# A change to a kernel

A Trainium2 kernel in raw Bass for eight cores. Each change is traced through the code before it is run; then its result is given, and at the end why.

## The inputs

From the reference program:

~~~python
kernel_name = 'mk_seq_preln_d1_jaxref_1024_7fe36c'
def setup_inputs(seed: int = 0):
    np.random.seed(seed)
    _w = jnp.asarray
    def _L0_attn_setup():
        import jax, jax.numpy as jnp
        import numpy as np
        C_EXP = 8.0
        key = jax.random.key(seed)
        k1, k2, k3, k4 = jax.random.split(key, 4)
        B, T, D = (8, 4096, 1024)
        x = jax.random.normal(k1, (B, T, D), dtype=jnp.float32)
        W_r = jax.random.normal(k2, (D, D), dtype=jnp.float32) * (1.0 / np.sqrt(D))
        W_i = jax.random.normal(k3, (D, D), dtype=jnp.float32) * (1.0 / np.sqrt(D))
        lambd = jax.random.normal(k4, (D,), dtype=jnp.float32)
        return {'x': x, 'W_r': W_r, 'W_i': W_i, 'lambd': lambd}
    _L0_attn_in = _L0_attn_setup()
    def _L0_ffn_setup():
        import jax, jax.numpy as jnp
        import numpy as np
        EPS = 1e-06
        LN_EPS = 1e-05
        def _absmean_core(W):
            gamma = jnp.mean(jnp.abs(W)) + EPS
            Ws = W / gamma
            Wq = jnp.sign(Ws) * jnp.minimum(jnp.round(jnp.abs(Ws)), 1.0)
            return (Wq, gamma)
        @jax.custom_vjp
        def absmean(W):
            return _absmean_core(W)[0]
        def _absmean_fwd(W):
            Wq, gamma = _absmean_core(W)
            return (Wq, gamma)
        def _absmean_bwd(gamma, g):
            return (g / gamma,)
        absmean.defvjp(_absmean_fwd, _absmean_bwd)
        def layernorm(x, w, b, eps=LN_EPS):
            mu = jnp.mean(x, axis=-1, keepdims=True)
            var = jnp.mean((x - mu) ** 2, axis=-1, keepdims=True)
            return (x - mu) * jax.lax.rsqrt(var + eps) * w + b
        key = jax.random.key(seed)
        k1, k2, k3 = jax.random.split(key, 3)
        d, h = (1024, 4096)
        B, T = (8, 2048)
        return {'x': jax.random.normal(k1, (B, T, d), jnp.float32), 'W_fc': jax.random.normal(k2, (h, d), jnp.float32), 'ln_w': jnp.ones((h,), jnp.float32), 'ln_b': jnp.zeros((h,), jnp.float32), 'W_proj': jax.random.normal(k3, (d, h), jnp.float32)}
    _L0_ffn_in = _L0_ffn_setup()
    _d = {
        "L0_attn_x": _L0_attn_in["x"],
        "L0_attn_W_r": _L0_attn_in["W_r"],
        "L0_attn_W_i": _L0_attn_in["W_i"],
        "L0_attn_lambd": _L0_attn_in["lambd"],
        "L0_ffn_W_fc": _L0_ffn_in["W_fc"],
        "L0_ffn_ln_w": _L0_ffn_in["ln_w"],
        "L0_ffn_ln_b": _L0_ffn_in["ln_b"],
        "L0_ffn_W_proj": _L0_ffn_in["W_proj"],
    }
    _x0 = _d["L0_attn_x"]
    _d["L0_attn_x"] = jax.random.normal(jax.random.fold_in(jax.random.key(seed), 1), (16, 2048, 1024), dtype=_x0.dtype)
    del _x0
    return _d
~~~

## The kernel

This version passes the check below.

~~~python
import numpy as np
import ml_dtypes
from contextlib import ExitStack
import concourse.bass as bass
import concourse.mybir as mybir
from concourse.bass_utils import run_bass_kernel_spmd
F32 = mybir.dt.float32
BF16 = mybir.dt.bfloat16
FP8 = mybir.dt.float8e4
I8 = mybir.dt.int8
AF = mybir.ActivationFunctionType
ALU = mybir.AluOpType
D = 1024
ND = 8
H = 4096
NH = 32
T = 512
NSUP = 8
EPS = 1e-5
QEPS = 1e-6
ENGS = ("sync", "tensor", "vector", "scalar", "gpsimd")
SEM_OF = {"tensor": "pe", "vector": "v", "scalar": "s", "gpsimd": "g"}
class Prog:
    def __init__(self, nc, es):
        self.nc = nc
        self.es = es
        self.queue = {e: [] for e in ENGS}
        self.handle = {}
        self.count = {}
        self.seen = {e: {} for e in ENGS}
        for name in SEM_OF.values():
            self.sem(name)
    def sem(self, name):
        self.handle[name] = self.es.enter_context(self.nc.semaphore(name))
        self.count[name] = 0
    def op(self, eng, fn):
        name = SEM_OF[eng]
        self.count[name] += 1
        h = self.handle[name]
        self.queue[eng].append(lambda E, fn=fn, h=h: fn(E).then_inc(h, 1))
        return (name, self.count[name])
    def quiet(self, eng, fn):
        self.queue[eng].append(fn)
    def dma(self, out, in_, name, eng="sync"):
        if name not in self.handle:
            self.sem(name)
        self.count[name] += 16
        h = self.handle[name]
        self.queue[eng].append(lambda E, o=out, i=in_, h=h: E.dma_start(o, i).then_inc(h, 16))
        return (name, self.count[name])
    def wait(self, eng, *toks):
        for tok in toks:
            if tok is None:
                continue
            name, v = tok
            assert 0 < v <= self.count[name], (name, v)
            if self.seen[eng].get(name, 0) >= v:
                continue
            self.seen[eng][name] = v
            h = self.handle[name]
            self.queue[eng].append(lambda E, h=h, v=v: E.wait_ge(h, v))
def build_nc():
    nc = bass.Bass("TRN2", target_bir_lowering=False, detect_race_conditions=True)
    es = ExitStack()
    p = Prog(nc, es)
    Xd = nc.dram_tensor("x", [NSUP, 128, ND * T], F32, kind="ExternalInput")
    WR = nc.dram_tensor("wr", [ND, 128, D], F32, kind="ExternalInput")
    WI = nc.dram_tensor("wi", [ND, 128, D], F32, kind="ExternalInput")
    WFC = nc.dram_tensor("wfc", [NH, 128, D], F32, kind="ExternalInput")
    WP = nc.dram_tensor("wp", [NH, 128, D], F32, kind="ExternalInput")
    LAM = nc.dram_tensor("lam", [128, ND], F32, kind="ExternalInput")
    LNW = nc.dram_tensor("lnw", [128, NH], F32, kind="ExternalInput")
    LNB = nc.dram_tensor("lnb", [128, NH], F32, kind="ExternalInput")
    Yd = nc.dram_tensor("y", [NSUP, 128, ND * T], F32, kind="ExternalOutput")
    sb = lambda name, shape, dt: es.enter_context(nc.sbuf_tensor(name, shape, dt))
    wr_q = sb("wr_q", [128, ND * D], BF16)
    wi_q = sb("wi_q", [128, ND * D], BF16)
    wfc_f = sb("wfc_f", [128, 8 * D], F32)
    wp_f = sb("wp_f", [128, 8 * D], F32)
    g_f = sb("g_f", [128, 8 * D], F32)
    xb = [sb("xb0", [128, ND * T], F32), sb("xb1", [128, ND * T], F32)]
    ln_f = [sb("ln0", [128, 2 * D], F32), sb("ln1", [128, 2 * D], F32)]
    t_a = sb("t_a", [128, 2 * T], F32)
    t_q = sb("t_q", [128, 2 * T], F32)
    rs_t = sb("rs_t", [128, T], F32)
    mb_t = sb("mb_t", [128, T], F32)
    r3_t = sb("r3_t", [128, 2 * T], F32)
    stx = sb("stx", [128, 2 * T], BF16)
    stq = sb("stq", [128, 2 * T], BF16)
    gsq_f = sb("gsq_f", [128, D], F32)
    tmp = sb("tmp", [128, 2 * T], F32)
    qi = sb("qi", [128, 2 * D], I8)
    ones_bf = sb("ones_bf", [128, 128], BF16)
    ones_f = sb("ones_f", [128, 128], F32)
    lam_pp = sb("lam_pp", [128, ND], F32)
    lnmc = sb("lnmc", [128, ND], F32)
    lnw_pp = sb("lnw_pp", [128, NH], F32)
    lnb_pp = sb("lnb_pp", [128, NH], F32)
    lnwb = sb("lnwb", [128, NH * 4], BF16)
    cw = sb("cw", [128, ND * 4], F32)
    cws = sb("cws", [128, ND * 2], F32)
    carry = sb("carry", [128, ND], F32)
    acc = sb("acc", [128, 2 * NH], F32)
    thr = sb("thr", [128, 4], F32)
    cst = sb("cst", [128, 2], F32)
    gp = es.enter_context(nc.psum_tensor("gp", [128, 4 * T], F32))
    yp = es.enter_context(nc.psum_tensor("yp", [128, 2 * T], F32))
    pY = [yp[:, 0:T], yp[:, T:2 * T]]
    pS = es.enter_context(nc.psum_tensor("pS", [128, T], F32))
    pQ = es.enter_context(nc.psum_tensor("pQ", [128, T], F32))
    wfc_q = wfc_f[:, :].bitcast(FP8)
    wp_q = wp_f[:, :].bitcast(FP8)
    gsq = gsq_f[:, :].bitcast(BF16)
    rs3_t = r3_t[:, 0:T]
    rm3_t = r3_t[:, T:2 * T]
    g_sb = g_f[:, :].bitcast(BF16)
    ln = [ln_f[0][:, :].bitcast(BF16), ln_f[1][:, :].bitcast(BF16)]
    ch = lambda buf, c: buf[:, c * T:(c + 1) * T]
    bank = lambda b: gp[:, b * T:(b + 1) * T]
    regions = {"F": wfc_f, "P": wp_f, "G": g_f, "X": xb[1], "A": ln_f[0], "L": ln_f[1], "Q": gsq_f, "R": r3_t}
    def place(name):
        n = int(name[1])
        return regions[name[0]][:, n * D:(n + 1) * D]
    pool_free = [[], [], [], []]
    y_free = [[], []]
    s_free = [[], []]
    x_tok = {}
    def load_x(k, c):
        x_tok[(k, c)] = p.dma(ch(xb[k % 2], c), Xd[k, :, c * T:(c + 1) * T], f"d_x{k % 2}{c}")
    def load_x_pair(k, c):
        tk = p.dma(xb[k % 2][:, c * T:(c + 2) * T], Xd[k, :, c * T:(c + 2) * T], f"d_x{k % 2}{c}")
        x_tok[(k, c)] = x_tok[(k, c + 1)] = tk
    for c in range(0, ND, 2):
        load_x_pair(0, c)
    t_lam = p.dma(lam_pp[:, :], LAM[:, :], "d_lam")
    t_lnw = p.dma(lnw_pp[:, :], LNW[:, :], "d_lnw")
    t_lnb = p.dma(lnb_pp[:, :], LNB[:, :], "d_lnb")
    wcast = {}
    p.wait("gpsimd", x_tok[(0, 2)])
    for e in range(ND):
        for key, dst, src in (("r", wr_q, WR), ("i", wi_q, WI)):
            wcast[(key, e)] = p.dma(dst[:, e * D:(e + 1) * D], src[e, :, :], f"d_w{key}{e}", "gpsimd")
    FC_PLACE = ("F0 G0 Q0 P0 F1 P1 P2 X0 F2 P3 X1 P4 F3 G1 X2 P5 "
                "F4 X3 P6 P7 F5 G2 L0 G3 F6 L1 R0 G4 F7 G5 G6 G7").split()
    fc_tile = {}
    p.wait("sync", wcast[("i", 4)])
    for h in range(NH):
        fc_tile[h] = p.dma(place(FC_PLACE[h]), WFC[h, :, :], "d_" + FC_PLACE[h])
    p.op("vector", lambda E: E.memset(cst[:, 0:1], EPS))
    p.op("vector", lambda E: E.memset(ones_bf[:, :], 1.0))
    tok_ones = p.op("vector", lambda E: E.memset(ones_f[:, :], 1.0 / 32))
    p.wait("vector", t_lnw, t_lnb)
    lnwb_v = lnwb[:, :].rearrange("p (c four) -> p c four", four=4)
    for j, src in ((0, lnw_pp), (2, lnb_pp)):
        tk = p.op("vector", lambda E, j=j, s=src: E.tensor_copy(lnwb_v[:, :, j], s[:, :]))
        p.wait("vector", tk)
        tok_lnwb = p.op("vector", lambda E, j=j, s=src: E.tensor_tensor(
            lnwb_v[:, :, j + 1], s[:, :], lnwb_v[:, :, j], ALU.subtract))
    p.wait("scalar", t_lam, tok_ones)
    tk = p.op("scalar", lambda E: E.activation(lnmc[:, :], lam_pp[:, :], AF.Exp, scale=-1.0))
    p.wait("scalar", tk)
    tk = p.op("scalar", lambda E: E.activation(lnmc[:, :], lnmc[:, :], AF.Ln, bias=1.0))
    p.wait("scalar", tk)
    tok_clam = p.op("scalar", lambda E: E.activation(lnmc[:, :], lnmc[:, :], AF.Ln, scale=8.0))
    st_use = [None, None]
    st_n = 0
    def stat_prep(k, c, x_ready, copy_on="scalar"):
        nonlocal st_n
        sl = st_n % 2
        st_n += 1
        buf = xb[k % 2]
        p.wait(copy_on, x_ready, st_use[sl])
        if copy_on == "vector":
            t1 = p.op("vector", lambda E: E.tensor_copy(ch(stx, sl), ch(buf, c)))
        else:
            t1 = p.op("scalar", lambda E: E.activation(ch(stx, sl), ch(buf, c), AF.Copy))
        p.wait("scalar", x_ready, st_use[sl])
        t2 = p.op("scalar", lambda E: E.activation(ch(stq, sl), ch(buf, c), AF.Square))
        return sl, t1, t2
    def stat_mm(prep, c, bS, bQ, free):
        sl, t1, t2 = prep
        p.wait("tensor", t1, t2, tok_ones)
        if c == 0:
            p.wait("tensor", *free[0], *free[1])
        p.quiet("tensor", lambda E: E.matmul(bS[:, :], ones_bf[:, :], ch(stx, sl), start=(c == 0), stop=(c == ND - 1)))
        st_use[sl] = p.op("tensor", lambda E: E.matmul(bQ[:, :], ones_bf[:, :], ch(stq, sl), start=(c == 0), stop=(c == ND - 1)))
        return st_use[sl]
    def rows_var(tok_stat, bS, bQ, free, n, RS, MB, old):
        p.wait("scalar", tok_stat, *old)
        p.op("scalar", lambda E: E.activation(MB[:, :], bS[:, :], AF.Copy, scale=-1.0 / n))
        ts = p.op("scalar", lambda E: E.activation(RS[:, :], bS[:, :], AF.Square, scale=1.0 / n))
        free[0] = [ts]
        p.wait("vector", tok_stat, ts)
        tv = p.op("vector", lambda E: E.scalar_tensor_tensor(RS[:, :], bQ[:, :], 1.0 / n, RS[:, :], ALU.mult, ALU.subtract))
        free[1] = [tv]
        return tv
    def rows_rs(tv, RS):
        p.wait("scalar", tv)
        tk = p.op("scalar", lambda E: E.activation(RS[:, :], RS[:, :], AF.Ln, bias=cst[:, 0:1]))
        p.wait("scalar", tk)
        return p.op("scalar", lambda E: E.activation(RS[:, :], RS[:, :], AF.Exp, scale=-0.5))
    def rows_a(tok_stat, bS, bQ, free, n, RS, MB, old):
        return rows_rs(rows_var(tok_stat, bS, bQ, free, n, RS, MB, old), RS)
    def table_for(func):
        p.quiet("scalar", lambda E: E.activation(cst[:, 1:2], cst[:, 0:1], func))
    def rows_b(tok_rs, RS, MB):
        p.wait("vector", tok_rs)
        tk = p.op("vector", lambda E: E.tensor_tensor(MB[:, :], MB[:, :], RS[:, :], ALU.mult))
        p.wait("vector", tk)
        return tk
    ln_tok = {}
    applied = []
    tmp_n = 0
    def tmp_slot():
        nonlocal tmp_n
        tmp_n += 1
        return tmp[:, (tmp_n % 2) * T:(tmp_n % 2 + 1) * T]
    def apply_ln(k, c, key):
        buf, out, tt = xb[k % 2], ln[k % 2], tmp_slot()
        p.wait("vector", x_tok[(k, c)])
        tk = p.op("vector", lambda E: E.tensor_tensor(tt, ch(buf, c), rs_t[:, :], ALU.mult))
        p.wait("vector", tk)
        tk = p.op("vector", lambda E: E.tensor_tensor(ch(out, c), tt, mb_t[:, :], ALU.add))
        ln_tok[(k, key, c)] = tk
        applied[:] = [tk]
        return tk
    mm_tok, a_tok, q_tok, l3_tok, qm_tok, e5_tok, x1_tok, scan_tok = {}, {}, {}, {}, {}, {}, {}, {}
    def gates_mm(k, e):
        q = e % 2
        p.wait("tensor", wcast[("i", e)])
        for half, wq in ((0, wr_q), (1, wi_q)):
            b = 2 * q + half
            p.wait("tensor", *pool_free[b])
            for d in range(ND):
                p.wait("tensor", ln_tok[(k, 1, d)])
                fn = lambda E, d=d, b=b, wq=wq: E.matmul(
                    bank(b), wq[:, e * D + d * 128:e * D + (d + 1) * 128], ch(ln[k % 2], d),
                    start=(d == 0), stop=(d == ND - 1))
                if half == 1 and d == ND - 1:
                    mm_tok[(k, e)] = p.op("tensor", fn)
                else:
                    p.quiet("tensor", fn)
    def gates_act_1(k, e):
        q = e % 2
        pair = gp[:, 2 * q * T:(2 * q + 2) * T]
        p.wait("scalar", mm_tok[(k, e)])
        return p.op("scalar", lambda E: E.activation(pair, pair, AF.Exp, scale=-1.0))
    def gates_act_2(k, e, tk):
        q = e % 2
        pair = gp[:, 2 * q * T:(2 * q + 2) * T]
        p.wait("scalar", tk)
        tk = p.op("scalar", lambda E: E.activation(pair, pair, AF.Ln, bias=1.0))
        p.wait("scalar", tk, tok_clam)
        if (k, e) in prev2:
            p.wait("scalar", scan_tok[prev2[(k, e)]])
        tk = p.op("scalar", lambda E: E.activation(ch(t_a, q), bank(2 * q), AF.Exp, scale=-1.0, bias=lnmc[:, e:e + 1]))
        pool_free[2 * q] = [tk]
        p.wait("scalar", tk)
        a_tok[(k, e)] = p.op("scalar", lambda E: E.activation(ch(t_a, q), ch(t_a, q), AF.Exp, scale=-1.0))
    def gates_q(k, e):
        q = e % 2
        p.wait("vector", a_tok[(k, e)])
        if (k, e) in prev2:
            p.wait("vector", x1_tok[prev2[(k, e)]])
        q_tok[(k, e)] = p.op("vector", lambda E: E.scalar_tensor_tensor(
            ch(t_q, q), ch(t_a, q), -1.0, ch(t_a, q), ALU.mult, ALU.mult))
    def gates_l3(k, e):
        q = e % 2
        p.wait("scalar", q_tok[(k, e)])
        l3_tok[(k, e)] = p.op("scalar", lambda E: E.activation(ch(t_q, q), ch(t_q, q), AF.Ln, bias=1.0))
    def gates_qm(k, e):
        q = e % 2
        p.wait("vector", l3_tok[(k, e)], mm_tok[(k, e)])
        qm_tok[(k, e)] = p.op("vector", lambda E: E.scalar_tensor_tensor(
            ch(t_q, q), ch(t_q, q), 0.5, bank(2 * q + 1), ALU.mult, ALU.subtract))
        pool_free[2 * q + 1] = [qm_tok[(k, e)]]
    def gates_e5(k, e):
        q = e % 2
        p.wait("scalar", qm_tok[(k, e)])
        e5_tok[(k, e)] = p.op("scalar", lambda E: E.activation(ch(t_q, q), ch(t_q, q), AF.Exp))
    def gates_scan(k, e):
        q = e % 2
        p.wait("vector", e5_tok[(k, e)])
        tk = p.op("vector", lambda E: E.tensor_tensor(ch(t_q, q), ch(t_q, q), ch(ln[k % 2], e), ALU.mult))
        p.wait("vector", tk)
        init = 0.0 if k % 4 == 0 else carry[:, e:e + 1]
        scan_tok[(k, e)] = p.op("vector", lambda E: E.tensor_tensor_scan(
            ch(t_q, q), ch(t_a, q), ch(t_q, q), init, ALU.mult, ALU.add))
    def gates_x1(k, e):
        q = e % 2
        buf = xb[k % 2]
        p.wait("vector", scan_tok[(k, e)])
        p.op("vector", lambda E: E.tensor_copy(carry[:, e:e + 1], t_q[:, q * T + T - 1:q * T + T]))
        x1_tok[(k, e)] = p.op("vector", lambda E: E.tensor_tensor(ch(buf, e), ch(buf, e), ch(t_q, q), ALU.add))
    order = [(k, e) for k in range(NSUP) for e in range(ND)]
    prev2 = {order[i]: order[i - 2] for i in range(2, len(order))}
    def gate_step(k, e, prep2, pe_fill=None, mid=None, copy_on="scalar"):
        gates_mm(k, e)
        if pe_fill:
            pe_fill()
        t1 = gates_act_1(k, e)
        if mid:
            mid()
        if e >= 1:
            gates_e5(k, e - 1)
        gates_act_2(k, e, t1)
        if e >= 1:
            gates_scan(k, e - 1)
        gates_q(k, e)
        if e >= 1:
            gates_x1(k, e - 1)
        if e >= 2:
            prep2[e - 2] = stat_prep(k, e - 2, x1_tok[(k, e - 2)], copy_on)
        gates_l3(k, e)
        gates_qm(k, e)
        if e >= 3:
            stat_mm(prep2[e - 3], e - 3, pS, pQ, s_free)
    def gate_tail(k, prep2, copy_on="scalar"):
        gates_e5(k, 7)
        prep2[6] = stat_prep(k, 6, x1_tok[(k, 6)], copy_on)
        gates_scan(k, 7)
        gates_x1(k, 7)
        prep2[7] = stat_prep(k, 7, x1_tok[(k, 7)], copy_on)
    def tail_stat(prep2, c):
        return stat_mm(prep2[c], c, pS, pQ, s_free)
    fc_tok, gelu_tok, gs_tok, sc_tok, st3_tok = {}, {}, {}, {}, {}
    wfc_ready = {}
    pend_tok = {}
    gsq_use = [None, None, None, None]
    gsq_first = []
    def fc_group(k, h):
        p.wait("tensor", wfc_ready.get(h) if k == 0 else None, *pool_free[h % 4])
        for d in range(ND):
            p.wait("tensor", ln_tok[(k, 2, d)])
            fn = lambda E, d=d: E.matmul(
                bank(h % 4), wfc_q[:, h * D + d * 128:h * D + (d + 1) * 128], ch(ln[k % 2], d),
                start=(d == 0), stop=(d == ND - 1))
            if d == ND - 1:
                fc_tok[(k, h)] = p.op("tensor", fn)
            else:
                p.quiet("tensor", fn)
    def gelu(k, h):
        p.wait("scalar", fc_tok[(k, h)], pend_tok.get((k - 1, ND - 1)))
        gelu_tok[(k, h)] = p.op("scalar", lambda E: E.activation(ch(g_sb, h), bank(h % 4), AF.Gelu))
        pool_free[h % 4] = [gelu_tok[(k, h)]]
    def gsquare(k, h):
        sl = h % 4
        p.wait("vector", gelu_tok[(k, h)], gsq_use[sl], *gsq_first)
        gs_tok[(k, h)] = p.op("vector", lambda E: E.tensor_tensor(ch(gsq, sl), ch(g_sb, h), ch(g_sb, h), ALU.mult))
    def stat3(k, b):
        p.wait("tensor", gs_tok[(k, 4 * b + 3)])
        if b == 0:
            p.wait("tensor", *s_free[0], *s_free[1])
        for out, src in ((pS, lambda j: ch(g_sb, 4 * b + j)), (pQ, lambda j: ch(gsq, j))):
            for j in range(4):
                fn = lambda E, out=out, j=j, m=src(j): E.matmul(
                    out[32 * j:32 * j + 32, :], ones_bf[:, 0:32], m, start=(b == 0), stop=(b == NH // 4 - 1))
                if out is pQ and j == 3:
                    tk = p.op("tensor", fn)
                else:
                    p.quiet("tensor", fn)
        for j in range(4):
            gsq_use[j] = tk
            st3_tok[(k, 4 * b + j)] = tk
    def sums3_out(k, old):
        p.wait("scalar", st3_tok[(k, NH - 1)], *old)
        ts = p.op("scalar", lambda E: E.activation(rs3_t[:, :], pS[:, :], AF.Copy))
        p.wait("vector", st3_tok[(k, NH - 1)], *old)
        tv = p.op("vector", lambda E: E.tensor_copy(rm3_t[:, :], pQ[:, :]))
        return ts, tv
    def sums3_mm(toks):
        p.wait("tensor", *toks)
        p.quiet("tensor", lambda E: E.matmul(pS[:, :], ones_f[:, :], rs3_t[:, :], start=True, stop=True))
        return p.op("tensor", lambda E: E.matmul(pQ[:, :], ones_f[:, :], rm3_t[:, :], start=True, stop=True))
    def rows3(tok):
        rs3 = rows_a(tok, pS, pQ, s_free, H, rs3_t, rm3_t, [])
        rows_b(rs3, rs3_t, rm3_t)
    def gscale(k, h):
        p.wait("vector", st3_tok[(k, h)])
        sc_tok[(k, h)] = p.op("vector", lambda E: E.tensor_scalar_mul(ch(g_sb, h), ch(g_sb, h), lnw_pp[:, h:h + 1]))
    def apply_halves(k, key):
        out = []
        for c in range(ND):
            st = {}
            def first(c=c, st=st):
                st["tt"] = tmp_slot()
                p.wait("vector", x_tok[(k, c)], *ln_first.get((k, c // 4), []))
                st["tk"] = p.op("vector", lambda E: E.tensor_tensor(st["tt"], ch(xb[k % 2], c), rs_t[:, :], ALU.mult))
            def second(c=c, st=st):
                p.wait("vector", st["tk"])
                tk = p.op("vector", lambda E: E.tensor_tensor(ch(ln[k % 2], c), st["tt"], mb_t[:, :], ALU.add))
                ln_tok[(k, key, c)] = tk
                applied[:] = [tk]
            out += [first, second]
        return out
    ln_first = {}
    PREP_AT = {0: 0, 1: 1, 3: 2, 4: 3, 6: 4, 7: 5, 9: 6, 10: 7}
    def feed(k, ln1_next, before_gelu=None, late=0):
        prep1 = {}
        rows1 = var1 = None
        fill = []
        for h in range(NH):
            if h == 0:
                table_for(AF.Gelu)
            fc_group(k, h)
            if h >= 4 and h % 4 == 0:
                stat3(k, h // 4 - 1)
            if before_gelu:
                before_gelu(h)
            gelu(k, h)
            gsquare(k, h)
            if h >= 4:
                gscale(k, h - 4)
            if ln1_next is not None:
                n = h - late
                if n in PREP_AT:
                    c = PREP_AT[n]
                    prep1[c] = stat_prep(ln1_next, c, x_tok[(ln1_next, c)])
                if n - 2 in PREP_AT:
                    c = PREP_AT[n - 2]
                    tok_st1 = stat_mm(prep1[c], c, pY[0], pY[1], y_free)
                if n == 13:
                    var1 = rows_var(tok_st1, pY[0], pY[1], y_free, D, rs_t, mb_t, applied)
                if n == 15:
                    rows1 = rows_rs(var1, rs_t)
                if n == 16:
                    rows_b(rows1, rs_t, mb_t)
                    fill = apply_halves(ln1_next, 1)
                for _ in range(-(-len(fill) // (NH - h))):
                    fill.pop(0)()
        assert not fill
    def feed_rest(k):
        stat3(k, NH // 4 - 1)
        for h in range(NH - 4, NH):
            gscale(k, h)
    y_tok, evac_tok, store_tok, cw_tok = {}, {}, {}, {}
    wp_ready = {}
    def y_part(k, d, kh0, kh1):
        b = d % 2
        if kh0 == 0:
            p.wait("tensor", *y_free[b])
            if k == 0:
                p.wait("tensor", *[wp_ready[i] for i in range(4 * d, 4 * d + 4)])
        for kh in range(kh0, kh1):
            p.wait("tensor", sc_tok[(k, kh)])
            fn = lambda E, kh=kh: E.matmul(
                pY[b][:, :], wp_q[:, (d * NH + kh) * 128:(d * NH + kh + 1) * 128], ch(g_sb, kh),
                start=(kh == 0), stop=(kh == NH - 1))
            if kh == NH - 1:
                y_tok[(k, d)] = p.op("tensor", fn)
                pend_tok[(k, d)] = y_tok[(k, d)]
            else:
                p.quiet("tensor", fn)
    def y_group(k, d):
        y_part(k, d, 0, NH)
    def evac(k, d):
        b = d % 2
        buf, tt = xb[k % 2], tmp_slot()
        p.wait("vector", y_tok[(k, d)])
        tk = p.op("vector", lambda E: E.tensor_tensor(tt, pY[b][:, :], rs3_t[:, :], ALU.mult))
        y_free[b] = [tk]
        p.wait("vector", tk, cw_tok[d])
        tk = p.op("vector", lambda E: E.scalar_tensor_tensor(tt, rm3_t[:, :], cws[:, 2 * d:2 * d + 1], tt, ALU.mult, ALU.add))
        p.wait("vector", tk)
        evac_tok[(k, d)] = p.op("vector", lambda E: E.scalar_tensor_tensor(
            ch(buf, d), tt, cws[:, 2 * d + 1:2 * d + 2], ch(buf, d), ALU.add, ALU.add))
        p.wait("sync", evac_tok[(k, d)])
        store_tok[(k, d)] = p.dma(Yd[k, :, d * T:(d + 1) * T], ch(buf, d), f"d_y{d}")
        if k + 2 < NSUP:
            if d >= 1:
                p.wait("sync", store_tok[(k, d - 1)])
                load_x(k + 2, d - 1)
            if d == ND - 1:
                p.wait("sync", store_tok[(k, d)])
                load_x(k + 2, d)
    def total_to_inv(col0, col):
        p.wait("tensor", *y_free[0], tok_ones)
        tg = p.op("tensor", lambda E: E.matmul(pY[0][:, 0:NH], ones_f[:, :], acc[:, col0:col0 + NH], start=True, stop=True))
        p.wait("vector", tg)
        tk = p.op("vector", lambda E: E.tensor_reduce(thr[:, col:col + 1], pY[0][:, 0:NH], mybir.AxisListType.X, ALU.add))
        y_free[0] = [tk]
        p.wait("vector", tk)
        tk = p.op("vector", lambda E: E.tensor_scalar(thr[:, col:col + 1], thr[:, col:col + 1], 32.0 / (H * D), QEPS, ALU.mult, ALU.add))
        p.wait("vector", tk)
        return p.op("vector", lambda E: E.reciprocal(thr[:, col + 1:col + 2], thr[:, col:col + 1]))
    def abs_act(src, tok_in, col, out):
        p.wait("scalar", tok_in)
        return p.op("scalar", lambda E: E.activation(out, src, AF.Abs, accum_out=acc[:, col:col + 1]))
    def abs_dve(src, tok_in, col):
        p.wait("vector", tok_in)
        return p.op("vector", lambda E: E.tensor_reduce(acc[:, col:col + 1], src, mybir.AxisListType.X, ALU.add,
                                                        apply_absolute_value=True))
    qi_use = [None, None]
    qi_n = 0
    def quant(eng, src, tok_in, tok_inv, col, dst, dst_free):
        nonlocal qi_n
        sl = qi_n % 2
        qi_n += 1
        q8 = qi[:, sl * D:(sl + 1) * D]
        inv = thr[:, col + 1:col + 2]
        p.wait(eng, tok_in, tok_inv, qi_use[sl])
        if eng == "vector":
            ta = p.op("vector", lambda E: E.tensor_scalar_mul(q8, src, inv))
        else:
            ta = p.op("scalar", lambda E: E.activation(q8, src, AF.Copy, scale=inv))
        p.wait("vector", ta, *dst_free)
        tb = p.op("vector", lambda E: E.tensor_scalar(dst, q8, 1.0, -1.0, ALU.min, ALU.max, saturate=False))
        qi_use[sl] = tb
        return ta, tb
    for c in range(ND):
        pr = stat_prep(0, c, x_tok[(0, c)], "vector")
        tk = stat_mm(pr, c, pY[0], pY[1], y_free)
    p.wait("scalar", t_lam, tok_ones)
    tl = p.op("scalar", lambda E: E.activation(lnmc[:, :], lam_pp[:, :], AF.Exp, scale=-1.0))
    p.wait("scalar", tl)
    tl = p.op("scalar", lambda E: E.activation(lnmc[:, :], lnmc[:, :], AF.Ln, bias=1.0))
    p.wait("scalar", tl)
    tok_clam = p.op("scalar", lambda E: E.activation(lnmc[:, :], lnmc[:, :], AF.Ln, scale=8.0))
    r1 = rows_a(tk, pY[0], pY[1], y_free, D, rs_t, mb_t, applied)
    rows_b(r1, rs_t, mb_t)
    for c in range(ND):
        apply_ln(0, c, 1)
    fc_abs = {}
    def fc_abs_dve(h):
        fc_abs[h] = abs_dve(place(FC_PLACE[h]), fc_tile[h], h)
    act_abs = []
    def fc_abs_act(h, junk):
        if len(act_abs) >= 2:
            p.wait("scalar", act_abs[-2])
        fc_abs[h] = abs_act(place(FC_PLACE[h]), fc_tile[h], h, junk)
        act_abs.append(fc_abs[h])
    DURING_GATES = {3: ((0,), (1,)), 4: ((2, 3), (4,)), 5: ((5, 6), (7,)), 6: ((8, 9), (10,)), 7: ((11, 12), (13,))}
    prep2 = {}
    for e in range(ND):
        gate_step(0, e, prep2, copy_on="vector")
        if e in DURING_GATES:
            on_dve, on_act = DURING_GATES[e]
            for h in on_dve:
                fc_abs_dve(h)
            for h in on_act:
                if not act_abs:
                    p.wait("scalar", *y_free[0], *y_free[1])
                if act_abs:
                    p.wait("scalar", act_abs[-1])
                fc_abs_act(h, yp[:, :])
    tail_stat(prep2, 5)
    gate_tail(0, prep2, "vector")
    tail_stat(prep2, 6)
    st2 = tail_stat(prep2, 7)
    p.wait("scalar", act_abs[-1])
    fc_abs_act(14, yp[:, :])
    y_free[0] = y_free[1] = [fc_abs[14]]
    v2 = rows_var(st2, pS, pQ, s_free, D, rs_t, mb_t, applied)
    r2 = rows_rs(v2, rs_t)
    rows_b(r2, rs_t, mb_t)
    for c in range(ND):
        apply_ln(0, c, 2)
    p.wait("scalar", x1_tok[(0, 7)])
    for h in range(15, 28):
        fc_abs_act(h, (t_a, t_q)[h % 2][:, :])
    p.wait("scalar", fc_abs[26], fc_abs[27])
    for h in range(28, NH):
        fc_abs_dve(h)
    p.wait("tensor", fc_abs[27], fc_abs[NH - 1])
    tok_inv_fc = total_to_inv(0, 0)
    wp_in, wp_abs = {}, {}
    p_order = [int(z[1]) for z in FC_PLACE if z[0] == "P"]
    wp_seq = [(8 + n, p_order[n % 8]) for n in range(24)] + [(i, i) for i in p_order]
    p_done = {}
    wp_next = 0
    def wp_load():
        nonlocal wp_next
        while wp_next < NH and wp_seq[wp_next][1] in p_done:
            i, s = wp_seq[wp_next]
            p.wait("sync", p_done.pop(s))
            wp_in[i] = p.dma(place(f"P{s}"), WP[i, :, :], f"d_P{s}")
            wp_next += 1
    wp_n = 0
    def wp_abs_next():
        nonlocal wp_n
        i, s = wp_seq[wp_n]
        src = place(f"P{s}")
        if i >= 8 and wp_n % 3 != 2:
            wp_abs[i] = abs_act(src, wp_in[i], NH + i, src)
        else:
            wp_abs[i] = abs_dve(src, wp_in[i], NH + i)
        p_done[s] = wp_abs[i]
        wp_n += 1
        wp_load()
    fc_a = {}
    def fc_quant(h):
        eng = "vector" if h % 4 == 3 else "scalar"
        z = FC_PLACE[h]
        fc_a[z], wfc_ready[h] = quant(eng, place(z), fc_tile[h], tok_inv_fc, 0, wfc_q[:, h * D:(h + 1) * D], [])
        if z[0] == "X":
            p.wait("sync", fc_a[z])
            load_x_pair(1, 2 * int(z[1]))
        if z[0] == "P":
            p_done[int(z[1])] = fc_a[z]
            wp_load()
    def feed0_gelu(h):
        if h < 14:
            fc_quant(4 + 2 * h)
            fc_quant(5 + 2 * h)
        if h % 4 == 0:
            p.wait("scalar", fc_a[f"G{h // 4}"])
        if h == 16:
            ln_first[(1, 0)] = [fc_a["L0"]]
            ln_first[(1, 1)] = [fc_a["L1"]]
        while wp_n < NH and wp_n in wp_in_order() and h >= 5 + 0.85 * wp_n:
            wp_abs_next()
    def wp_in_order():
        return range(wp_next)
    for h in range(4):
        fc_quant(h)
    gsq_first[:] = [fc_a["Q0"]]
    feed(0, 1, before_gelu=feed0_gelu, late=5)
    while wp_n < NH:
        wp_abs_next()
    wp_src = {i: (place(f"P{i}"), wp_in[i]) for i in range(8)}
    slot_of = {}
    rot = [f"P{s}" for s in range(2, 8)] + ["A0", "A1", "Q0"]
    used_at = {"A0": -3, "A1": -2, "Q0": -1}
    for i in range(8, NH):
        ok = [z for z in rot if z[0] != "P" or 4 * int(z[1]) > i]
        z = min(ok, key=lambda z: (used_at.get(z, int(z[1]))))
        slot_of[i] = z
        used_at[z] = 100 + i
    slot_read = {"A0": [fc_tok[(0, NH - 1)]], "A1": [fc_tok[(0, NH - 1)]]}
    wp_a = {}
    pending = list(range(8, NH))
    def wp_reload(i):
        z = slot_of[i]
        p.wait("sync", *slot_read[z])
        wp_src[i] = (place(z), p.dma(place(z), WP[i, :, :], "d_" + z))
    def slot_ready(i):
        z = slot_of[i]
        users = ([int(z[1])] if z[0] == "P" else []) + [j for j in range(8, i) if slot_of[j] == z]
        return z in slot_read and all(u in wp_a for u in users)
    def wp_reloads():
        while pending and slot_ready(pending[0]):
            wp_reload(pending.pop(0))
    def wp_quant(i):
        src, tok_in = wp_src[i]
        eng = "vector" if i % 4 == 3 else "scalar"
        wp_a[i], wp_ready[i] = quant(eng, src, tok_in, tok_inv_p[0], 2, wp_q[:, i * D:(i + 1) * D],
                                     slot_read.get(f"P{i // 4}", []) if i // 4 != i else [])
        slot_read[f"P{i}" if i < 8 else slot_of[i]] = [wp_a[i]]
        wp_reloads()
    def cw_mm(d):
        b = d % 2
        p.wait("tensor", *[wp_ready[i] for i in range(4 * d, 4 * d + 4)], tok_lnwb, *y_free[b])
        for kh in range(NH):
            fn = lambda E, kh=kh: E.matmul(
                pY[b][:, 0:4], wp_q[:, (d * NH + kh) * 128:(d * NH + kh + 1) * 128], lnwb[:, 4 * kh:4 * kh + 4],
                start=(kh == 0), stop=(kh == NH - 1))
            if kh == NH - 1:
                tk = p.op("tensor", fn)
            else:
                p.quiet("tensor", fn)
        return tk
    def cw_out(d, tk):
        b = d % 2
        p.wait("vector", tk)
        tk = p.op("vector", lambda E: E.tensor_copy(cw[:, 4 * d:4 * d + 4], pY[b][:, 0:4]))
        y_free[b] = [tk]
        p.wait("vector", tk)
        v = cw[:, 4 * d:4 * d + 4].rearrange("p (a two) -> p a two", two=2)
        cw_tok[d] = p.op("vector", lambda E: E.tensor_tensor(cws[:, 2 * d:2 * d + 2], v[:, :, 0], v[:, :, 1], ALU.add))
    tok_inv_p = []
    def weights_step(n):
        if n == 0:
            slot_read["Q0"] = [st3_tok[(0, NH - 1)]]
            wp_reloads()
        for i in range(4 * n, 4 * n + 4):
            wp_quant(i)
    def half(k, n):
        y_part(k, n // 2, n % 2 * 16, n % 2 * 16 + 16)
    def gates_with_projection(k):
        prep2 = {}
        out3 = {}
        def fill_0():
            feed_rest(k - 1)
        def mid_0():
            out3["toks"] = sums3_out(k - 1, [evac_tok[(k - 2, ND - 1)]])
        def fill_1():
            out3["mm"] = sums3_mm(out3["toks"])
            half(k - 1, 0)
        def mid_1():
            rows3(out3["mm"])
        table_for(AF.Exp)
        gate_step(k, 0, prep2, fill_0, mid_0)
        gate_step(k, 1, prep2, fill_1, mid_1)
        for e in range(2, ND):
            gate_step(k, e, prep2, lambda: half(k - 1, e - 1))
            if e in (3, 5, 7):
                evac(k - 1, (e - 3) // 2)
        half(k - 1, 7)
        return prep2
    def gates_with_weights():
        prep2 = {}
        out3 = {}
        def fill_0():
            feed_rest(0)
            p.wait("tensor", *[wp_abs[i] for i, s in wp_seq])
            tok_inv_p.append(total_to_inv(NH, 2))
        def mid_0():
            out3["toks"] = sums3_out(0, [fc_a["R0"]])
            weights_step(0)
        def fill_1():
            out3["mm"] = sums3_mm(out3["toks"])
            out3["cw"] = cw_mm(0)
        def mid_1():
            rows3(out3["mm"])
            weights_step(1)
        table_for(AF.Exp)
        gate_step(1, 0, prep2, fill_0, mid_0)
        gate_step(1, 1, prep2, fill_1, mid_1)
        cw_out(0, out3["cw"])
        for e in range(2, ND):
            def fill():
                half(0, e - 2)
                if e % 2 == 1:
                    out3["cw"] = cw_mm((e - 1) // 2)
            gate_step(1, e, prep2, fill, lambda: weights_step(e))
            if e % 2 == 1:
                cw_out((e - 1) // 2, out3["cw"])
            if e in (4, 6):
                evac(0, (e - 4) // 2)
        half(0, 6)
        half(0, 7)
        evac(0, 2)
        cw_out(4, cw_mm(4))
        return prep2
    for k in range(1, NSUP):
        prep2 = gates_with_projection(k) if k > 1 else gates_with_weights()
        tail_stat(prep2, 5)
        gate_tail(k, prep2)
        y_part(k - 1, 4, 0, 9)
        evac(k - 1, 3)
        tail_stat(prep2, 6)
        y_part(k - 1, 4, 9, 20)
        if k == 1:
            cw_out(5, cw_mm(5))
        st2 = tail_stat(prep2, 7)
        y_part(k - 1, 4, 20, NH)
        r2 = rows_a(st2, pS, pQ, s_free, D, rs_t, mb_t, applied)
        y_part(k - 1, 5, 0, 16)
        evac(k - 1, 4)
        if k == 1:
            cw_out(6, cw_mm(6))
        y_part(k - 1, 5, 16, NH)
        rows_b(r2, rs_t, mb_t)
        for c in range(5):
            apply_ln(k, c, 2)
        y_group(k - 1, 6)
        evac(k - 1, 5)
        if k == 1:
            cw_out(7, cw_mm(7))
            p.wait("vector", *slot_read["A0"], *slot_read["A1"])
            gsq_first[:] = slot_read["Q0"]
        for c in range(5, ND):
            apply_ln(k, c, 2)
        y_group(k - 1, 7)
        evac(k - 1, 6)
        evac(k - 1, 7)
        feed(k, k + 1 if k + 1 < NSUP else None)
    k = NSUP - 1
    table_for(AF.Exp)
    y_part(k, 0, 0, 16)
    feed_rest(k)
    out3 = sums3_out(k, [evac_tok[(k - 1, ND - 1)]])
    y_part(k, 0, 16, NH)
    rows3(sums3_mm(out3))
    for d in range(1, ND):
        y_group(k, d)
        evac(k, d - 1)
    evac(k, ND - 1)
    for d in range(ND):
        p.wait("sync", store_tok[(NSUP - 1, d)])
    with nc.Block() as blk:
        @blk.sync
        def _(E):
            for f in p.queue["sync"]:
                f(E)
        @blk.tensor
        def _(E):
            for f in p.queue["tensor"]:
                f(E)
        @blk.vector
        def _(E):
            for f in p.queue["vector"]:
                f(E)
        @blk.scalar
        def _(E):
            for f in p.queue["scalar"]:
                f(E)
        @blk.gpsimd
        def _(E):
            for f in p.queue["gpsimd"]:
                f(E)
    es.close()
    return nc
_NC_CACHE = None
def kernel(L0_attn_x, L0_attn_W_r, L0_attn_W_i, L0_attn_lambd,
           L0_ffn_W_fc, L0_ffn_ln_w, L0_ffn_ln_b, L0_ffn_W_proj):
    global _NC_CACHE
    f32 = lambda a: np.asarray(a, dtype=np.float32)
    x = f32(L0_attn_x).reshape(16, 4, T, ND, 128).transpose(0, 1, 4, 3, 2)
    x = np.ascontiguousarray(x).reshape(16 * 4, 128, ND * T)
    tiles = lambda w, m, c: np.ascontiguousarray(
        f32(w).reshape(m, 128, c, 128).transpose(0, 3, 2, 1))
    wr = tiles(L0_attn_W_r, ND, ND).reshape(ND, 128, D)
    wi = tiles(L0_attn_W_i, ND, ND).reshape(ND, 128, D)
    wfc = tiles(L0_ffn_W_fc, NH, ND).reshape(NH, 128, D)
    wp = tiles(L0_ffn_W_proj, ND, NH).reshape(ND, 128, 4, 8, 128).transpose(0, 2, 1, 3, 4)
    wp = np.ascontiguousarray(wp).reshape(NH, 128, D)
    lam = np.ascontiguousarray(f32(L0_attn_lambd).reshape(ND, 128).T)
    lnw = np.ascontiguousarray(f32(L0_ffn_ln_w).reshape(NH, 128).T)
    lnb = np.ascontiguousarray(f32(L0_ffn_ln_b).reshape(NH, 128).T)
    if _NC_CACHE is None:
        _NC_CACHE = build_nc()
    nc = _NC_CACHE
    in_maps = []
    for c in range(8):
        in_maps.append({
            "x": np.ascontiguousarray(x[NSUP * c:NSUP * (c + 1)]),
            "wr": wr, "wi": wi, "wfc": wfc, "wp": wp,
            "lam": lam, "lnw": lnw, "lnb": lnb,
        })
    res = run_bass_kernel_spmd(nc, in_maps, core_ids=list(range(8)))
    y = np.concatenate([np.asarray(res.results[c]["y"]) for c in range(8)], axis=0)
    y = y.reshape(16, 4, 128, ND, T).transpose(0, 1, 4, 3, 2).reshape(16, 4 * T, D)
    return np.ascontiguousarray(y, dtype=np.float32)
~~~

## The check

Each version is built for the chip and then run in the instruction-level simulator with its race detector on. The run must end, and the outputs must be finite and agree with the reference within bounds. A version can fail by a data race, a semaphore race, a deadlock, NaN or inf, wrong values, a read of memory that it has not written, or a refusal by the build. The simulator fills memory that was never written with NaN and refuses most reads of bytes that still belong to an earlier tile.

## Change 1, to the kernel above

~~~diff
--- before.py
+++ after.py
@@ -185,6 +185,29 @@
         p.quiet("tensor", lambda E: E.matmul(bS[:, :], ones_bf[:, :], ch(stx, sl), start=(c == 0), stop=(c == ND - 1)))
         st_use[sl] = p.op("tensor", lambda E: E.matmul(bQ[:, :], ones_bf[:, :], ch(stq, sl), start=(c == 0), stop=(c == ND - 1)))
         return st_use[sl]
+    def stat_pair(preps, c, buf, free):
+        p.wait("tensor", *preps[c][1:], *preps[c + 1][1:], tok_ones)
+        if c == 0:
+            p.wait("tensor", *free[0])
+        for first, src in ((0, stx), (64, stq)):
+            for j in range(2):
+                sl = preps[c + j][0]
+                fn = lambda E, first=first, src=src, j=j, sl=sl: E.matmul(
+                    buf[first + 32 * j:first + 32 * j + 32, :], ones_bf[:, 0:32], ch(src, sl),
+                    start=(c == 0), stop=(c == ND - 2))
+                if first and j:
+                    tk = p.op("tensor", fn)
+                else:
+                    p.quiet("tensor", fn)
+        st_use[0] = st_use[1] = tk
+        return tk
+    def sums_out(tok_stat, buf, dst, old):
+        p.wait("scalar", tok_stat, *old)
+        return p.op("scalar", lambda E: E.activation(dst[:, :], buf[:, :], AF.Copy))
+    def sums_mm(tok, src, bS, bQ, free):
+        p.wait("tensor", tok, *free[1])
+        p.quiet("tensor", lambda E: E.matmul(bS[:, :], ones_f[0:64, :], src[0:64, :], start=True, stop=True))
+        return p.op("tensor", lambda E: E.matmul(bQ[:, :], ones_f[64:128, :], src[64:128, :], start=True, stop=True))
     def rows_var(tok_stat, bS, bQ, free, n, RS, MB, old):
         p.wait("scalar", tok_stat, *old)
         p.op("scalar", lambda E: E.activation(MB[:, :], bS[:, :], AF.Copy, scale=-1.0 / n))
@@ -298,6 +321,8 @@
         gates_mm(k, e)
         if pe_fill:
             pe_fill()
+        if e in (4, 6):
+            stat_pair(prep2, e - 4, pS, s_free)
         t1 = gates_act_1(k, e)
         if mid:
             mid()
@@ -313,16 +338,12 @@
             prep2[e - 2] = stat_prep(k, e - 2, x1_tok[(k, e - 2)], copy_on)
         gates_l3(k, e)
         gates_qm(k, e)
-        if e >= 3:
-            stat_mm(prep2[e - 3], e - 3, pS, pQ, s_free)
     def gate_tail(k, prep2, copy_on="scalar"):
         gates_e5(k, 7)
         prep2[6] = stat_prep(k, 6, x1_tok[(k, 6)], copy_on)
         gates_scan(k, 7)
         gates_x1(k, 7)
         prep2[7] = stat_prep(k, 7, x1_tok[(k, 7)], copy_on)
-    def tail_stat(prep2, c):
-        return stat_mm(prep2[c], c, pS, pQ, s_free)
     fc_tok, gelu_tok, gs_tok, sc_tok, st3_tok = {}, {}, {}, {}, {}
     wfc_ready = {}
     pend_tok = {}
@@ -351,27 +372,20 @@
         p.wait("tensor", gs_tok[(k, 4 * b + 3)])
         if b == 0:
             p.wait("tensor", *s_free[0], *s_free[1])
-        for out, src in ((pS, lambda j: ch(g_sb, 4 * b + j)), (pQ, lambda j: ch(gsq, j))):
-            for j in range(4):
-                fn = lambda E, out=out, j=j, m=src(j): E.matmul(
-                    out[32 * j:32 * j + 32, :], ones_bf[:, 0:32], m, start=(b == 0), stop=(b == NH // 4 - 1))
-                if out is pQ and j == 3:
-                    tk = p.op("tensor", fn)
-                else:
-                    p.quiet("tensor", fn)
+        for n in (0, 2):
+            for first, src in ((0, lambda j: ch(g_sb, 4 * b + j)), (64, lambda j: ch(gsq, j))):
+                for j in (n, n + 1):
+                    at = first + 32 * (j - n)
+                    fn = lambda E, at=at, j=j, m=src(j): E.matmul(
+                        pS[at:at + 32, :], ones_bf[:, 0:32], m,
+                        start=(b == 0 and j < 2), stop=(b == NH // 4 - 1 and j >= 2))
+                    if first and j == 3:
+                        tk = p.op("tensor", fn)
+                    else:
+                        p.quiet("tensor", fn)
         for j in range(4):
             gsq_use[j] = tk
             st3_tok[(k, 4 * b + j)] = tk
-    def sums3_out(k, old):
-        p.wait("scalar", st3_tok[(k, NH - 1)], *old)
-        ts = p.op("scalar", lambda E: E.activation(rs3_t[:, :], pS[:, :], AF.Copy))
-        p.wait("vector", st3_tok[(k, NH - 1)], *old)
-        tv = p.op("vector", lambda E: E.tensor_copy(rm3_t[:, :], pQ[:, :]))
-        return ts, tv
-    def sums3_mm(toks):
-        p.wait("tensor", *toks)
-        p.quiet("tensor", lambda E: E.matmul(pS[:, :], ones_f[:, :], rs3_t[:, :], start=True, stop=True))
-        return p.op("tensor", lambda E: E.matmul(pQ[:, :], ones_f[:, :], rm3_t[:, :], start=True, stop=True))
     def rows3(tok):
         rs3 = rows_a(tok, pS, pQ, s_free, H, rs3_t, rm3_t, [])
         rows_b(rs3, rs3_t, rm3_t)
@@ -394,10 +408,9 @@
             out += [first, second]
         return out
     ln_first = {}
-    PREP_AT = {0: 0, 1: 1, 3: 2, 4: 3, 6: 4, 7: 5, 9: 6, 10: 7}
     def feed(k, ln1_next, before_gelu=None, late=0):
         prep1 = {}
-        rows1 = var1 = None
+        rows1 = None
         fill = []
         for h in range(NH):
             if h == 0:
@@ -413,21 +426,24 @@
                 gscale(k, h - 4)
             if ln1_next is not None:
                 n = h - late
-                if n in PREP_AT:
-                    c = PREP_AT[n]
-                    prep1[c] = stat_prep(ln1_next, c, x_tok[(ln1_next, c)])
-                if n - 2 in PREP_AT:
-                    c = PREP_AT[n - 2]
-                    tok_st1 = stat_mm(prep1[c], c, pY[0], pY[1], y_free)
+                if n in (2, 4, 6, 8):
+                    tok_st1 = stat_pair(prep1, n - 2, pY[0], y_free)
+                if 0 <= n < ND:
+                    prep1[n] = stat_prep(ln1_next, n, x_tok[(ln1_next, n)])
+                if n == 9:
+                    rows1 = sums_out(tok_st1, pY[0], rs_t, applied)
+                if n == 10:
+                    rows1 = sums_mm(rows1, rs_t, pY[0], pY[1], y_free)
+                if n == 11:
+                    rows1 = rows_var(rows1, pY[0], pY[1], y_free, D, rs_t, mb_t, applied)
                 if n == 13:
-                    var1 = rows_var(tok_st1, pY[0], pY[1], y_free, D, rs_t, mb_t, applied)
-                if n == 15:
-                    rows1 = rows_rs(var1, rs_t)
-                if n == 16:
+                    rows1 = rows_rs(rows1, rs_t)
+                if n == 14:
                     rows_b(rows1, rs_t, mb_t)
                     fill = apply_halves(ln1_next, 1)
-                for _ in range(-(-len(fill) // (NH - h))):
-                    fill.pop(0)()
+                if n > 14 and fill:
+                    for _ in range(-(-len(fill) // (NH - 1 - h))):
+                        fill.pop(0)()
         assert not fill
     def feed_rest(k):
         stat3(k, NH // 4 - 1)
@@ -543,10 +559,10 @@
                 if act_abs:
                     p.wait("scalar", act_abs[-1])
                 fc_abs_act(h, yp[:, :])
-    tail_stat(prep2, 5)
+    stat_pair(prep2, 4, pS, s_free)
     gate_tail(0, prep2, "vector")
-    tail_stat(prep2, 6)
-    st2 = tail_stat(prep2, 7)
+    st2 = sums_out(stat_pair(prep2, 6, pS, s_free), pS, rs_t, applied)
+    st2 = sums_mm(st2, rs_t, pS, pQ, s_free)
     p.wait("scalar", act_abs[-1])
     fc_abs_act(14, yp[:, :])
     y_free[0] = y_free[1] = [fc_abs[14]]
@@ -647,26 +663,29 @@
                                      slot_read.get(f"P{i // 4}", []) if i // 4 != i else [])
         slot_read[f"P{i}" if i < 8 else slot_of[i]] = [wp_a[i]]
         wp_reloads()
-    def cw_mm(d):
-        b = d % 2
-        p.wait("tensor", *[wp_ready[i] for i in range(4 * d, 4 * d + 4)], tok_lnwb, *y_free[b])
-        for kh in range(NH):
-            fn = lambda E, kh=kh: E.matmul(
-                pY[b][:, 0:4], wp_q[:, (d * NH + kh) * 128:(d * NH + kh + 1) * 128], lnwb[:, 4 * kh:4 * kh + 4],
-                start=(kh == 0), stop=(kh == NH - 1))
-            if kh == NH - 1:
-                tk = p.op("tensor", fn)
-            else:
-                p.quiet("tensor", fn)
+    def cw_mm(*ds):
+        if ds[0] == 0:
+            p.wait("tensor", *s_free[1])
+        for d in ds:
+            p.wait("tensor", *[wp_ready[i] for i in range(4 * d, 4 * d + 4)], tok_lnwb)
+            for kh in range(NH):
+                fn = lambda E, d=d, kh=kh: E.matmul(
+                    pQ[:, 4 * d:4 * d + 4], wp_q[:, (d * NH + kh) * 128:(d * NH + kh + 1) * 128], lnwb[:, 4 * kh:4 * kh + 4],
+                    start=(kh == 0), stop=(kh == NH - 1))
+                if kh == NH - 1:
+                    tk = p.op("tensor", fn)
+                else:
+                    p.quiet("tensor", fn)
         return tk
-    def cw_out(d, tk):
-        b = d % 2
+    def cw_out(tk, d0, d1):
         p.wait("vector", tk)
-        tk = p.op("vector", lambda E: E.tensor_copy(cw[:, 4 * d:4 * d + 4], pY[b][:, 0:4]))
-        y_free[b] = [tk]
+        tk = p.op("vector", lambda E: E.tensor_copy(cw[:, 4 * d0:4 * d1], pQ[:, 4 * d0:4 * d1]))
+        s_free[1] = [tk]
         p.wait("vector", tk)
-        v = cw[:, 4 * d:4 * d + 4].rearrange("p (a two) -> p a two", two=2)
-        cw_tok[d] = p.op("vector", lambda E: E.tensor_tensor(cws[:, 2 * d:2 * d + 2], v[:, :, 0], v[:, :, 1], ALU.add))
+        v = cw[:, 4 * d0:4 * d1].rearrange("p (a two) -> p a two", two=2)
+        tk = p.op("vector", lambda E: E.tensor_tensor(cws[:, 2 * d0:2 * d1], v[:, :, 0], v[:, :, 1], ALU.add))
+        for d in range(d0, d1):
+            cw_tok[d] = tk
     tok_inv_p = []
     def weights_step(n):
         if n == 0:
@@ -682,9 +701,9 @@
         def fill_0():
             feed_rest(k - 1)
         def mid_0():
-            out3["toks"] = sums3_out(k - 1, [evac_tok[(k - 2, ND - 1)]])
+            out3["toks"] = sums_out(st3_tok[(k - 1, NH - 1)], pS, rs3_t, [evac_tok[(k - 2, ND - 1)]])
         def fill_1():
-            out3["mm"] = sums3_mm(out3["toks"])
+            out3["mm"] = sums_mm(out3["toks"], rs3_t, pS, pQ, s_free)
             half(k - 1, 0)
         def mid_1():
             rows3(out3["mm"])
@@ -705,50 +724,42 @@
             p.wait("tensor", *[wp_abs[i] for i, s in wp_seq])
             tok_inv_p.append(total_to_inv(NH, 2))
         def mid_0():
-            out3["toks"] = sums3_out(0, [fc_a["R0"]])
+            out3["toks"] = sums_out(st3_tok[(0, NH - 1)], pS, rs3_t, [fc_a["R0"]])
             weights_step(0)
         def fill_1():
-            out3["mm"] = sums3_mm(out3["toks"])
-            out3["cw"] = cw_mm(0)
+            out3["mm"] = sums_mm(out3["toks"], rs3_t, pS, pQ, s_free)
         def mid_1():
             rows3(out3["mm"])
             weights_step(1)
         table_for(AF.Exp)
         gate_step(1, 0, prep2, fill_0, mid_0)
         gate_step(1, 1, prep2, fill_1, mid_1)
-        cw_out(0, out3["cw"])
         for e in range(2, ND):
             def fill():
                 half(0, e - 2)
-                if e % 2 == 1:
-                    out3["cw"] = cw_mm((e - 1) // 2)
+                out3["cw"] = cw_mm(e - 2)
             gate_step(1, e, prep2, fill, lambda: weights_step(e))
-            if e % 2 == 1:
-                cw_out((e - 1) // 2, out3["cw"])
+            cw_out(out3["cw"], e - 2, e - 1)
             if e in (4, 6):
                 evac(0, (e - 4) // 2)
         half(0, 6)
         half(0, 7)
         evac(0, 2)
-        cw_out(4, cw_mm(4))
+        cw_out(cw_mm(6, 7), 6, 8)
         return prep2
     for k in range(1, NSUP):
         prep2 = gates_with_projection(k) if k > 1 else gates_with_weights()
-        tail_stat(prep2, 5)
+        stat_pair(prep2, 4, pS, s_free)
         gate_tail(k, prep2)
         y_part(k - 1, 4, 0, 9)
         evac(k - 1, 3)
-        tail_stat(prep2, 6)
-        y_part(k - 1, 4, 9, 20)
-        if k == 1:
-            cw_out(5, cw_mm(5))
-        st2 = tail_stat(prep2, 7)
-        y_part(k - 1, 4, 20, NH)
+        y_part(k - 1, 4, 9, 26)
+        st2 = sums_out(stat_pair(prep2, 6, pS, s_free), pS, rs_t, applied)
+        y_part(k - 1, 4, 26, NH)
+        st2 = sums_mm(st2, rs_t, pS, pQ, s_free)
         r2 = rows_a(st2, pS, pQ, s_free, D, rs_t, mb_t, applied)
         y_part(k - 1, 5, 0, 16)
         evac(k - 1, 4)
-        if k == 1:
-            cw_out(6, cw_mm(6))
         y_part(k - 1, 5, 16, NH)
         rows_b(r2, rs_t, mb_t)
         for c in range(5):
@@ -756,7 +767,6 @@
         y_group(k - 1, 6)
         evac(k - 1, 5)
         if k == 1:
-            cw_out(7, cw_mm(7))
             p.wait("vector", *slot_read["A0"], *slot_read["A1"])
             gsq_first[:] = slot_read["Q0"]
         for c in range(5, ND):
@@ -769,9 +779,9 @@
     table_for(AF.Exp)
     y_part(k, 0, 0, 16)
     feed_rest(k)
-    out3 = sums3_out(k, [evac_tok[(k - 1, ND - 1)]])
+    out3 = sums_out(st3_tok[(k, NH - 1)], pS, rs3_t, [evac_tok[(k - 1, ND - 1)]])
     y_part(k, 0, 16, NH)
-    rows3(sums3_mm(out3))
+    rows3(sums_mm(out3, rs3_t, pS, pQ, s_free))
     for d in range(1, ND):
         y_group(k, d)
         evac(k, d - 1)
~~~

### Trace

1. Hunks in order.
 - New `stat_pair`: four 32-column matmuls into the quadrants of one bank. `sums_out`: ACT copy of that bank to SBUF. `sums_mm`: two K=64 fp32 matmuls into bS and bQ.
 - `gate_step`: pairs at e=4 and 6 replace `stat_mm`; `tail_stat` is gone.
 - `stat3`: pS alone now holds sums in quadrants 0-1 and squares in 2-3. `sums3_out` and `sums3_mm` are gone.
 - `feed`: new schedule for the next LN1 statistics in pY; the `fill` divisor changes.
 - k=0 gates end: pair, `sums_out`, `sums_mm` through rs_t.
 - `cw_mm` and `cw_out`: moved from pY to columns 4d:4d+4 of pQ, with other waits.
 - `gates_with_projection`, `gates_with_weights`, the main loop and the end use the new helpers.

2. `stat_pair` slots. Does a stage get overwritten before its pair reads it? `st_n` advances eight per pass, so even c takes slot 0 and odd c slot 1. Prep 0 and 1 are made at e=2 and 3; the pair at e=4 comes before prep 2, and sets `st_use[0] = st_use[1] = tk`, for which `stat_prep` waits. The pair at e=6 takes 2 and 3, the one after the loop 4 and 5, and the last, after `gate_tail`, 6 and 7. In `feed`, n=2 issues pair 0 before prep 2, and n=8 issues pair 6 after prep 7. Closed by `p.wait(copy_on, x_ready, st_use[sl])`.

3. Accumulation bits of `stat_pair`. c=0 starts four times, each in its own quadrant: 0, 32, 64, 96. The Trainium skill's PSUM page says a starting matmul clears only the bank × quadrants it writes, so none clears another. c=2, 4, 6 accumulate; in each call j=0 and j=1 lie in different quadrants.

4. `stat3` bits. For b=0, n=0 writes j=0,1 at 0 and 32 with start, then squares at 64 and 96 with start; n=2 adds j=2,3 to the same places without start. For b=7 only j>=2 has stop. The token is the `first and j == 3` matmul, the last issued, and matmuls complete in program order. Each quadrant gets one start.

5. `sums_mm` arithmetic. Rows 0-31 of src all hold the first partial and rows 32-63 the second. With ones_f = 1/32, K=64 gives 32(s0+s1)/32, the full sum; rows 64-127 do the same for squares. Both operands start at partition 64 in the second matmul, and the two row tiles write different banks.

6. Freeing of pS and pQ. `sums_mm` writes bS after waiting for tok, the ACT copy that read it, and bQ after `*free[1]`. `rows_var` then sets free[0] to the ACT Square and free[1] to the DVE op. `stat_pair` at c=0 needs only free[0], as it leaves bQ alone. For pY the same holds: pY[0] by y_free[0], pY[1] by y_free[1] in `sums_mm`. rs_t as scratch is guarded by `applied`, and rs3_t by `evac_tok[(k-2,7)]` or `fc_a["R0"]`; rm3_t is written later on the same ACT queue that took that wait.

7. `feed` timing. With late=5, n=0 is h=5; x chunks 0-1 come from X0, tile 7, quantized at h=1, and X3, tile 17, at h=6, before chunk 6 at h=11. Hence x_tok exists. Fill starts at h=20 with 16 items over 31-h=11, two at a time; at h=30 the divisor is 1 and all left are popped, so at h=31 `fill` is empty and no division by zero occurs. `ln_first` is set at h=16, before h=20.

8. `cw_mm` values. Is cw(0) damaged by the start of cw(1)? Start clears bits of the whole bank, not data, and group 0 is complete in PE order. Groups 6 and 7 run one after the other. So the sums are right, columns disjoint.

9. `cw_mm` against `cw_out`. The first trip: step e=2 issues `cw_mm(0)` on PE after `p.wait("tensor", *s_free[1])`, which is the DVE op of `rows3`; that closes the entry. At the end of step 2, DVE gets `E.tensor_copy(cw[:, 4 * d0:4 * d1], pQ[:, 4 * d0:4 * d1])`, a read of pQ columns 0:4. Step 3 issues `cw_mm(1)`, writing columns 4:8 of the same 2 KiB bank on all partitions. Does it wait for that read? The only wait on the readers is under `if ds[0] == 0:`, so ds=(1,) skips it.

10. Indirect order for the same pair. Before `cw_mm(1)` PE waits in `gates_mm(1,3)` for pool_free[2] (ACT, e=1) and pool_free[3] = `qm_tok[(1,1)]`, on DVE in step 1, before `cw_out(0)`. `wcast` and `ln_tok` are old. `half(0,1)` waits only for `sc_tok`, from `feed_rest(0)` at the latest. `wp_ready[4..7]` comes from `weights_step(1)`, DVE in step 1. The step 3 call has no `stat_pair`. None of these vector counts reaches the copy, issued after `qm(1,2)`. So nothing orders the DVE read of pQ with the PE write.

11. Middle and last trips. `cw_mm(2)` at e=4: `gates_mm(1,4)` waits `qm(1,2)`, still ahead of `cw_out(0)`, and wp_ready 8..11 is from step 2's mid, also ahead. At e=5, `qm(1,3)` finally covers `cw_out(0)` but not `cw_out(1)`, which follows it. `cw_mm(6, 7)` takes no wait on `cw_out(5)` beyond wp_ready 24..31, from steps 6 and 7: step 7's quant precedes `cw_out(5)` at that step's end, and `half(0,6)` waits y_free[1] from evac(0,1) of step 6. Unordered again.

12. Does a disjoint column range excuse it? The PSUM page of the Trainium skill says a TensorE write and a VectorE read of one bank × quadrant at once is a collision even at disjoint columns, and asks for guarding by bank. The old code alternated two pY banks and waited `*y_free[b]` for each d; that wait went with the block. The later uses of pQ are guarded: `cw_out` sets `s_free[1]`, for which the tail `sums_mm` waits.

13. Deadlock. `cw_mm(e-2)` needs weights quantized in step e-2's mid, and each `cw_tok[d]` is set before its `evac`. Every pair's preps are issued earlier on ACT. No cycle shows.

14. Forecast. Statistics, slots and arithmetic hold. The one open place is pQ, used bank-wide by PE writes while DVE reads earlier columns, with no wait between from d=1 onward. A detector that judges PSUM by bank should report it on the missing order; only one that compares bytes alone would let the version through. Values would otherwise agree.

Verdict before the run: it fails with a data race (chance of passing: 13 in 100).

### Result

The version failed with a data race.

~~~text
PsumBankConflict: PSUM bank conflict (core 0): DVE READ(pQ) and the earlier PE WRITE(pQ) both use PSUM bank 7, partitions 0-31, and nothing orders them: the earlier instruction is PE instruction #664 and engine DVE is only synchronized with PE instructions through #600.
Prior Instruction I-1219 :  PE Matmult out=[dt.float32@pQ_set+4:[[512, 128], [1, 4]]] in=[dt.bfloat16@lnwb_set+124:[[128, 128], [1, 4]], dt.float8e4@wp_f_set+8064:[[32768, 128], [1, 128]]] start_tensor_calc=False stop_tensor_calc=True tile_size=(128, 128) tile_position=(0, 0)  update:S[pe]++1
Current Instruction I-7911 : DVE TensorCopy out=[dt.float32@cw_set:[[32, 128], [1, 4]]] in=[dt.float32@pQ_set:[[512, 128], [1, 4]]]  update:S[v]++1
~~~

## Trying a fix

Step 9 found it: PE #664 writes `pQ_set+4` (d=1, kh=31: wp offset 8064), while DVE, synchronized through #600, reads columns 0:4 in `cw_out(0)`. Every `cw_mm` call must wait for `s_free[1]`, which also covers the later trips and (6, 7).

~~~diff
--- before.py
+++ after.py
@@ -665,6 +665,5 @@
         wp_reloads()
     def cw_mm(*ds):
-        if ds[0] == 0:
-            p.wait("tensor", *s_free[1])
+        p.wait("tensor", *s_free[1])
         for d in ds:
             p.wait("tensor", *[wp_ready[i] for i in range(4 * d, 4 * d + 4)], tok_lnwb)
~~~

At each call `s_free[1]` holds the previous `cw_out` copy, or at d=0 the DVE op of `rows3`, so PE never writes bank 7 under a DVE read. No deadlock appears: that copy ends DVE's preceding step and needs only the preceding `cw_mm`, already ahead in the PE queue. Groups 6 and 7 have no read between them. The remaining risk is a later fault hidden by the early stop; slots, freeing and fill counts of the other hunks recount clean. Chance of passing: 87 in 100.

The patched version passed the check.

The run confirms that waiting at each call orders bank 7's accesses, and shows no hidden second fault; the patched version was not run on a chip. This is a cure. It gives up the overlap of `cw_mm(d)` with the copy out of pQ in the preceding `cw_out`; one shared bank stays. The try's "that copy ends DVE's preceding step" is false: `cws`'s `tensor_tensor` follows it, and in steps 4 and 6 an `evac` too.

## Why change 1 failed

The rule is in the message and on the Trainium skill's PSUM page: two engines are kept apart by bank and 32-partition quadrant, whatever the columns. Before the change, `*y_free[b]`, waited for at every d, held each group back until its pY bank had been read.

A chip would be harmed where the accesses overlap: that page gives `PSUM_COLLISION` and wrong data for the reader, even at disjoint columns.

The trace in hindsight. The trace's forecast was right. Steps 9, 10 and 12 decided it.

Step 7, "two at a time", does not hold for all 16 items: with late=5 two go at h=20 to 24 (10) and one at h=25 to 30 (6); with late=0 one goes at each of h=15 to 30. The list still ends empty.

Step 13, "Every pair's preps are issued earlier on ACT", is false for k=0, where `copy_on="vector"` puts the stx copy on DVE.

The result settles step 14's doubt: the checker does not compare bytes alone; its message names the bank and the partitions 0-31. Step 11's later pairs were not reported by the failing run; the patched version orders them with the same wait.

To carry over. When results for several groups move into different columns of one PSUM bank, check that each group's first matmul is ordered, by its own wait or an earlier one, after the other engine's reads of earlier groups in that bank and the quadrants it writes, unless those reads themselves wait for that group's last matmul or a later one, not only that the columns are disjoint.
